# A change to a kernel

A Trainium2 kernel in Tile for eight cores. Each change is traced through the code before it is run; then its result is given, and at the end why.

## The inputs

From the reference program:

~~~python
kernel_name = 'mk_adj_resnorm_d4_adj_r2_86e9fc'
~~~

The reference program's inputs, by name, type and shape, before any split over the cores:

~~~text
x: bfloat16 [128, 64, 256]
adj: bfloat16 [128, 64, 64]
nodemask: bfloat16 [128, 64]
L0_gnn_W1: bfloat16 [512, 256]
L0_gnn_b1: bfloat16 [512]
L0_gnn_gamma: bfloat16 [512]
L0_gnn_beta: bfloat16 [512]
L0_gnn_W2: bfloat16 [256, 512]
L0_gnn_b2: bfloat16 [256]
L1_gnn_Wqk: bfloat16 [256, 512]
L1_gnn_Wv: bfloat16 [256, 256]
L2_gnn_Wq: bfloat16 [256, 256]
L2_gnn_bq: bfloat16 [256]
L2_gnn_Wk: bfloat16 [256, 256]
L2_gnn_bk: bfloat16 [256]
L2_gnn_Wv: bfloat16 [256, 256]
L2_gnn_bv: bfloat16 [256]
L2_gnn_Wo: bfloat16 [256, 256]
L2_gnn_bo: bfloat16 [256]
L3_gnn_Wqk: bfloat16 [256, 256]
L3_gnn_bqk: bfloat16 [256]
L3_gnn_Wl: bfloat16 [256, 256]
L3_gnn_bl: bfloat16 [256]
L3_gnn_Wr: bfloat16 [256, 256]
L3_gnn_Wd: bfloat16 [256, 1]
L3_gnn_bd: bfloat16 [256]
~~~

## The kernel

This version passes the check below.

~~~python
from concourse import mybir
import concourse.bass as bass
from concourse.libnrt import ArmIdentity
from concourse.kernels.custom_comms.operand import get_peer_info
F = mybir.dt.float32
B = mybir.dt.bfloat16
AF = mybir.ActivationFunctionType
OP = mybir.AluOpType
AX = mybir.AxisListType
T = 2
NT = 8
NG = NT // T
R = T * 128
EPS = 1e-5
SC2 = 2.0 * 32 ** -0.5
PA = {k.logical: k.pa for k in (ArmIdentity(i, n=128) for i in range(128))}
def peer(arm, r, back=False):
    other = PA[arm.logical - arm.logical % 8 + r]
    return get_peer_info(other, arm.pa) if back else get_peer_info(arm.pa, other)
def input_shard_spec():
    s = ("core_a", "core_b", "hbm")
    return {"x": (s, None, None), "adj": (s, None, None), "nodemask": (s, None)}
def kernel(tc, ins, outs):
    nc = tc.nc
    v, a, g, pe = nc.vector, nc.scalar, nc.gpsimd, nc.tensor
    with tc.tile_pool(name="cst", bufs=1) as cst, \
         tc.tile_pool(name="wk", bufs=1) as wk, \
         tc.tile_pool(name="ps", bufs=2, space=bass.MemoryType.PSUM) as psp:
        cur = [0]
        def P(tag=None):
            k = cur[0] if tag is None else tag
            return psp.tile([128, 512], F, name=f"ps{k}", tag=f"ps{k}")
        W = {}
        def K(shape, dt, name, tag=None):
            return wk.tile(shape, dt, name=f"{name}_{cur[0]}", tag=f"{tag or name}_{cur[0]}")
        def C(shape, dt, name):
            return cst.tile(shape, dt, name=name)
        def mm(out, l, r, s=True, e=True, **k):
            pe.matmul(out, lhsT=l, rhs=r, start=s, stop=e, **k)
        x = ins["x"][:, :, :].flatten_outer_dims()
        adj = ins["adj"][:, :, :]
        warm = C([128, 8], F, "warm")
        v.memset(warm[:], 0.0)
        a.activation(out=warm[:, 0:4], in_=warm[:, 4:8], func=AF.Tanh)
        A_bd = C([128, NT, 128], B, "A_bd")
        g.memset(A_bd[0:64, :, 64:128], 0.0)
        v.memset(A_bd[64:128, :, 0:64], 0.0)
        adjp = adj.rearrange("(t h) q k -> h q t k", h=2)
        dma = nc.sync
        dma.dma_start(A_bd[0:64, :, 0:64], adjp[0])
        dma.dma_start(A_bd[64:128, :, 64:128], adjp[1])
        def loadw(name):
            w = ins[name][:, :]
            o, i = w.shape
            t = C([128, o // 128, i], B, "n_" + name)
            dma.dma_start(t[:], w.rearrange("(c p) i -> p c i", p=128))
            return t
        def bcast(nm):
            t = C([128, 256], B, "bc_" + nm)
            src = ins[nm][:] if len(ins[nm].shape) == 1 else ins[nm][:, :].rearrange("a b -> (a b)")
            dma.dma_start(t[:], src.unsqueeze(0).to_broadcast([128, 256]))
            return t
        vec = C([128, 128], B, "vec")
        g.memset(vec[:], 0.0)
        vcol = {}
        NV = 0
        def loadv(*names):
            nonlocal NV
            for nm in names:
                n = ins[nm].shape[0] // 128
                dma.dma_start(vec[NV:NV + n, :], ins[nm][:].rearrange("(c p) -> c p", p=128))
                vcol[nm] = NV
                NV += n
        W1n = loadw("L0_gnn_W1")
        xt = C([128, NT, 256], B, "xt")
        xr = x.rearrange("(t p) d -> p t d", p=128)
        dma.dma_start(xt[:, 0:T, :], xr[:, 0:T, :])
        loadv("L0_gnn_b1", "L0_gnn_gamma", "L0_gnn_beta")
        W2n = loadw("L0_gnn_W2")
        loadv("L2_gnn_bq", "L2_gnn_bk", "L2_gnn_bv", "L3_gnn_bqk", "L3_gnn_bd")
        dma.dma_start(xt[:, T:, :], xr[:, T:, :])
        b2B = bcast("L0_gnn_b2")
        Wqk1 = loadw("L1_gnn_Wqk")
        Wv1 = loadw("L1_gnn_Wv")
        nmT = C([T, NG, 128], B, "nmT")
        dma.dma_start(nmT[:], ins["nodemask"][:, :].rearrange("(g t h) n -> t g (h n)", t=T, h=2))
        nm8 = C([128, 128], B, "nm8")
        g.memset(nm8[:], 0.0)
        dma.dma_start(nm8[0:NT, :], ins["nodemask"][:, :].rearrange("(t h) n -> t (h n)", h=2))
        W2q = loadw("L2_gnn_Wq")
        W2k = loadw("L2_gnn_Wk")
        W2v = loadw("L2_gnn_Wv")
        Aq = C([128, 16, 64], B, "Aq")
        adjq = adj.rearrange("g q k -> q g k")
        dma.dma_start(Aq[0:64], adjq)
        dma.dma_start(Aq[64:128], adjq)
        W2o = loadw("L2_gnn_Wo")
        boB0 = bcast("L2_gnn_bo")
        WdB = bcast("L3_gnn_Wd")
        W3q = loadw("L3_gnn_Wqk")
        W3l = loadw("L3_gnn_Wl")
        W3r = loadw("L3_gnn_Wr")
        blB = bcast("L3_gnn_bl")
        idf = C([128, 128], F, "idf")
        g.memset(idf[:], 0.0)
        g.affine_select(out=idf[:], in_=idf[:], compare_op=OP.not_equal, fill=1.0, base=0,
                        pattern=[[-1, 128]], channel_multiplier=1)
        I = C([128, 128], B, "I")
        g.tensor_copy(out=I[:], in_=idf[:])
        I2 = C([128, 128], B, "I2")
        g.tensor_scalar(out=I2[:], in0=idf[:], scalar1=2.0, scalar2=None, op0=OP.mult)
        ones = C([128, 128], B, "ones")
        g.memset(ones[:], 1.0)
        onesm = C([128, 128], B, "onesm")
        g.memset(onesm[:], 1.0 / 512)
        nhalf = C([128, 8], F, "nhalf")
        g.memset(nhalf[:], -0.5)
        Ib = I[:].unsqueeze(1).to_broadcast([128, NT, 128])
        H_bd = C([128, NT, 128], B, "H_bd")
        v.tensor_scalar(out=H_bd[:], in0=A_bd[:], scalar1=0.0, scalar2=None, op0=OP.not_equal)
        HT = C([128, NT, 128], B, "HT")
        ATI = C([128, NT, 2, 128], B, "ATI")
        AT = C([128, NT, 128], B, "AT")
        pc = P(0)
        for t in range(NT):
            mm(pc[:, t:t + 1], H_bd[:, t, :], ones[:, 0:1])
        for hf in range(2):
            sl = slice(hf * 4, hf * 4 + 4)
            pt = P(1 + hf)
            for t in range(4):
                mm(pt[:, t * 128:(t + 1) * 128], A_bd[:, hf * 4 + t, :], I[:])
            v.tensor_scalar(out=HT[:, sl, :].rearrange("p t c -> p (t c)"), in0=pt[:], scalar1=0.0,
                            scalar2=None, op0=OP.not_equal)
            a.activation(out=AT[:, sl, :].rearrange("p t c -> p (t c)"), in_=pt[:], func=AF.Copy)
        rB = C([128, NT], F, "rB")
        v.tensor_scalar(out=rB[:], in0=pc[:, 0:NT], scalar1=0.5, scalar2=None, op0=OP.max)
        v.reciprocal(out=rB[:], in_=rB[:])
        wcol = C([128, NT], B, "wcol")
        v.tensor_tensor(out=wcol[:], in0=AT[:, :, 0], in1=AT[:, :, 64], op=OP.add)
        HTs = C([128, NT, 128], B, "HTs")
        pd = P(3)
        Dn = C([128, NT], F, "Dn")
        Dm = C([128, NT], F, "Dm")
        G = C([128, NT, 128], B, "G")
        GT = C([128, NT, 128], B, "GT")
        for t in range(NT):
            mm(pd[:, t:t + 1], HT[:, t, :], wcol[:, t:t + 1])
        v.tensor_scalar(out=Dm[:], in0=pd[:, 0:NT], scalar1=0.0, scalar2=None, op0=OP.is_gt)
        v.tensor_scalar(out=Dn[:], in0=pd[:, 0:NT], scalar1=1e-30, scalar2=None, op0=OP.max)
        v.reciprocal(out=Dn[:], in_=Dn[:])
        v.tensor_tensor(out=Dn[:], in0=Dn[:], in1=Dm[:], op=OP.mult)
        for hf in range(2):
            sl = slice(hf * 4, hf * 4 + 4)
            v.tensor_tensor(out=HTs[:, sl, :], in0=HT[:, sl, :],
                            in1=rB[:, sl].unsqueeze(2).to_broadcast([128, 4, 128]), op=OP.mult)
            pS = P(hf)
            for t in range(4):
                mm(pS[:, t * 128:(t + 1) * 128], HTs[:, hf * 4 + t, :], HT[:, hf * 4 + t, :])
            v.tensor_tensor(out=G[:, sl, :], in0=pS[:].rearrange("p (t c) -> p t c", t=4),
                            in1=Dn[:, sl].unsqueeze(2).to_broadcast([128, 4, 128]), op=OP.mult)
            pG = P(hf)
            for t in range(4):
                mm(pG[:, t * 128:(t + 1) * 128], G[:, hf * 4 + t, :], I[:])
            a.activation(out=GT[:, sl, :].rearrange("p t c -> p (t c)"), in_=pG[:], func=AF.Copy)
        cnt = [0]
        def evac(out, in_, scale=None):
            cnt[0] += 1
            if cnt[0] % 2:
                if scale is None:
                    v.tensor_copy(out=out, in_=in_)
                else:
                    v.tensor_scalar(out=out, in0=in_, scalar1=scale, scalar2=None, op0=OP.mult)
            else:
                a.activation(out=out, in_=in_, func=AF.Copy, scale=1.0 if scale is None else scale)
        def transw(Wn, name, scale=None, dst=None, tag=3):
            oc, ni = Wn.shape[1], Wn.shape[2]
            ic = ni // 128
            WT = C([128, ic, oc * 128], B, name) if dst is None else dst
            per = 512 // (oc * 128)
            for i0 in range(0, ic, per):
                p = P(tag)
                for i in range(per):
                    for o in range(oc):
                        mm(p[:, (i * oc + o) * 128:(i * oc + o + 1) * 128],
                           Wn[:, o, (i0 + i) * 128:(i0 + i + 1) * 128], I[:])
                evac(WT[:, i0:i0 + per, :], p[:].rearrange("p (i o) -> p i o", i=per), scale)
            return WT
        pv = P(3)
        mm(pv[:, 0:128], vec[:], I[:])
        cols = C([128, NV], F, "cols")
        v.tensor_copy(out=cols[:], in_=pv[:, 0:NV])
        colsb = C([128, NV], B, "colsb")
        v.tensor_copy(out=colsb[:], in_=pv[:, 0:NV])
        colsh = C([128, NV], F, "colsh")
        v.tensor_scalar(out=colsh[:], in0=pv[:, 0:NV], scalar1=0.5, scalar2=None, op0=OP.mult)
        W1T = transw(W1n, "W1T", tag=2)
        W2T = transw(W2n, "W2T", tag=3)
        W2g = C([128, 4, 256], B, "W2g")
        gc = vcol["L0_gnn_gamma"]
        for k in range(4):
            v.tensor_scalar(out=W2g[:, k, :], in0=W2T[:, k, :], scalar1=cols[:, gc + k:gc + k + 1],
                            scalar2=None, op0=OP.mult)
        pm = P(2)
        for k in range(4):
            mm(pm[:, 0:256], onesm[:], W2g[:, k, :], k == 0, k == 3)
        W2c = C([128, 4, 257], B, "W2c")
        v.tensor_tensor(out=W2c[:, :, 0:256], in0=W2g[:], in1=pm[:, 0:256].unsqueeze(1).to_broadcast([128, 4, 256]),
                        op=OP.subtract)
        g.memset(W2c[:, :, 256:257], 1.0 / 512)
        pb = P(3)
        bc = vcol["L0_gnn_beta"]
        for k in range(4):
            mm(pb[:, 0:256], colsb[:, bc + k:bc + k + 1].to_broadcast([128, 128]), W2T[:, k, :], k == 0, k == 3)
        bwB = C([128, 256], B, "bwB")
        a.activation(out=bwB[:], in_=pb[:, 0:256], func=AF.Copy)
        def lnorm(srcs, out, t0, name):
            n = len(srcs)
            st = K([128, n, 6], F, "st")
            mv = K([128, n, 2], F, "mv")
            for t in range(n):
                v.bn_stats(out=st[:, t, :], in_=srcs[t])
            for t in range(n):
                v.bn_aggr(out=mv[:, t, :], in_=st[:, t, :])
            ve = K([128, n], F, "ve")
            rs = K([128, n], F, "rs")
            v.tensor_scalar(out=ve[:], in0=mv[:, :, 1], scalar1=EPS, scalar2=None, op0=OP.add)
            g.tensor_tensor(out=rs[:], in0=ve[:], in1=nhalf[:, 0:n], op=OP.pow)
            return mv, rs
        def apply_v(eng, out, src, mv, rs, t):
            eng.tensor_scalar(out=out, in0=src, scalar1=mv[:, t, 0:1], scalar2=rs[:, t:t + 1],
                              op0=OP.subtract, op1=OP.mult)
        def negmr(mv, rs, n):
            nm = K([128, n], F, "nmr")
            v.scalar_tensor_tensor(out=nm[:], in0=mv[:, :, 0], scalar=-1.0, in1=rs[:], op0=OP.mult, op1=OP.mult)
            return nm
        st_ = {}
        def L0(gi):
            cur[0] = gi
            yield
            cur[0] = gi
            pg = P()
            pgv = pg[:].rearrange("p (c r) -> p c r", c=2)
            for c in range(2):
                for t in range(T):
                    mm(pgv[:, c, t * 128:(t + 1) * 128], xt[:, gi * T + t, c * 128:(c + 1) * 128], GT[:, gi * T + t, :])
            GxT = K([128, 2, R], B, "GxT", "E")
            a.activation(out=GxT[:], in_=pgv, func=AF.Copy)
            h1 = K([128, 4, R], B, "h1", "A")
            sq = K([128, 4, R], B, "sq", "Bq")
            b1 = vcol["L0_gnn_b1"]
            for hp in range(2):
                yield
                cur[0] = gi
                ph = P()
                for h in range(2):
                    hc = hp * 2 + h
                    for k in range(2):
                        mm(ph[:, h * R:(h + 1) * R], W1T[:, k, hc * 128:(hc + 1) * 128], GxT[:, k, :], k == 0, k == 1)
                for h in range(2):
                    hc = hp * 2 + h
                    a.activation(out=h1[:, hc, :], in_=ph[:, h * R:(h + 1) * R], func=AF.Relu,
                                 bias=cols[:, b1 + hc:b1 + hc + 1])
                g.tensor_tensor(out=sq[:, 2 * hp:2 * hp + 2, :], in0=h1[:, 2 * hp:2 * hp + 2, :],
                                in1=h1[:, 2 * hp:2 * hp + 2, :], op=OP.mult)
            st = K([128, T, 2], F, "st0")
            pms = []
            for t in range(T):
                yield
                cur[0] = gi
                p = P()
                for k in range(4):
                    mm(p[:, 0:257], h1[:, k, t * 128:(t + 1) * 128], W2c[:, k, :], k == 0, k == 3)
                for k in range(4):
                    mm(p[:, 257:258], sq[:, k, t * 128:(t + 1) * 128], onesm[:, 0:1], k == 0, k == 3)
                v.tensor_copy(out=st[:, t, :], in_=p[:, 256:258])
                pms.append(p)
            mmn = K([128, T], F, "mmn")
            v.tensor_tensor(out=mmn[:], in0=st[:, :, 0], in1=st[:, :, 0], op=OP.mult)
            v.tensor_tensor(out=mmn[:], in0=st[:, :, 1], in1=mmn[:], op=OP.subtract)
            v.tensor_scalar(out=mmn[:], in0=mmn[:], scalar1=0.0, scalar2=EPS, op0=OP.max, op1=OP.add)
            rs = K([128, T], F, "rs0")
            g.tensor_tensor(out=rs[:], in0=mmn[:], in1=nhalf[:, 0:T], op=OP.pow)
            m = K([128, T, 256], B, "m", "Fm")
            for t in range(T):
                a.activation(out=m[:, t, :], in_=pms[t][:, 0:256], func=AF.Copy, scale=rs[:, t:t + 1])
            yield
            cur[0] = gi
            py = P()
            for t in range(T):
                o = py[:, t * 256:(t + 1) * 256]
                tt = gi * T + t
                mm(o, I2[:], xt[:, tt, :], True, False)
                mm(o, I[:], b2B[:], False, False)
                mm(o, GT[:, tt, :], bwB[:], False, False)
                mm(o, GT[:, tt, :], m[:, t, :], False, True)
            srcs = [py[:, t * 256:(t + 1) * 256] for t in range(T)]
            mv, rs = lnorm(srcs, None, 0, "0")
            yield
            cur[0] = gi
            x1 = K([128, T, 256], B, "x1")
            nm = negmr(mv, rs, T)
            for t in range(T):
                a.activation(out=x1[:, t, :], in_=srcs[t], func=AF.Identity, bias=nm[:, t:t + 1], scale=rs[:, t:t + 1])
            st_["x1", gi] = x1
        def prepL1():
            pn = P(2)
            mm(pn[:, 0:128], nm8[:], I[:])
            nmc = C([128, NT], F, "nmc")
            v.tensor_copy(out=nmc[:], in_=pn[:, 0:NT])
            g.tensor_tensor(out=ATI[:, :, 0, :], in0=AT[:], in1=nmc[:].unsqueeze(2).to_broadcast([128, NT, 128]), op=OP.mult)
            g.tensor_copy(out=ATI[:, :, 1, :], in_=Ib)
            WqT = C([128, 2, 256], B, "WqT1")
            WkT = C([128, 2, 256], B, "WkT1")
            for W, off in ((WqT, 0), (WkT, 256)):
                p = P(2)
                for i in range(2):
                    for o in range(2):
                        mm(p[:, (i * 2 + o) * 128:(i * 2 + o + 1) * 128],
                           Wqk1[:, o, off + i * 128:off + (i + 1) * 128], I[:])
                evac(W[:], p[:].rearrange("p (i o) -> p i o", i=2))
            MT = C([128, 2, 256], B, "MT")
            p = P(2)
            for dc in range(2):
                for k in range(2):
                    mm(p[:, dc * 256:(dc + 1) * 256], WkT[:, k, dc * 128:(dc + 1) * 128], WqT[:, k, :], k == 0, k == 1)
            evac(MT[:], p[:].rearrange("p (i o) -> p i o", i=2))
            st_["MT"] = MT
            for i in range(NG):
                wp = C([128, 128], F, f"wp{i}")
                g.memset(wp[:], 0.0)
                pp = C([128, 128], F, f"pp{i}")
                g.memset(pp[:], 0.0)
                st_["wp", i], st_["pp", i] = wp, pp
        def L1(gi):
            cur[0] = gi
            x1 = st_["x1", gi]
            MT, wp, pp = st_["MT"], st_["wp", gi], st_["pp", gi]
            uxs = []
            for t in range(T):
                tt = gi * T + t
                yield
                cur[0] = gi
                pu = P()
                for c in range(2):
                    mm(pu[:, c * 256:(c + 1) * 256], x1[:, t, c * 128:(c + 1) * 128],
                       ATI[:, tt, :, :].rearrange("p a b -> p (a b)"))
                ux = K([128, 2, 2, 128], B, f"ux{t}")
                a.activation(out=ux[:].rearrange("p c u n -> p (c u n)"), in_=pu[:], func=AF.Copy)
                uxs.append(ux)
            yield
            cur[0] = gi
            pr = P()
            for t in range(T):
                for c in range(2):
                    mm(pr[:, t * 256:(t + 1) * 256], uxs[t][:, c, 0, :], MT[:, c, :], c == 0, c == 1)
            for t in range(T):
                junk = K([128, 256], B, "junk", "M1")
                v.tensor_tensor_reduce(out=junk[:], in0=pr[:, t * 256:(t + 1) * 256], in1=x1[:, t, :], scale=1.0, scalar=0.0,
                                       op0=OP.mult, op1=OP.add, accum_out=wp[:, t:t + 1])
            yield
            cur[0] = gi
            pw = P()
            pe.transpose(pw[:, 0:128], wp[:], idf[:])
            wm = K([T, 2, 64], F, "wm")
            v.tensor_tensor(out=wm[:].rearrange("p a b -> p (a b)"), in0=pw[0:T, 0:128], in1=nmT[:, gi, :], op=OP.mult)
            mx = K([T, 2], F, "mx1")
            v.tensor_reduce(out=mx[:], in_=wm[:], axis=AX.X, op=OP.max)
            v.tensor_tensor(out=wm[:], in0=wm[:], in1=mx[:].unsqueeze(2).to_broadcast([T, 2, 64]), op=OP.subtract)
            ew = K([T, 2, 64], F, "ew")
            a.activation(out=ew[:], in_=wm[:], func=AF.Exp, scale=1.0 / 16)
            sm = K([T, 2], F, "sm1")
            v.tensor_reduce(out=sm[:], in_=ew[:], axis=AX.X, op=OP.add)
            v.reciprocal(out=sm[:], in_=sm[:])
            v.tensor_tensor(out=pp[0:T, :].rearrange("p (a b) -> p a b", a=2), in0=ew[:],
                            in1=sm[:].unsqueeze(2).to_broadcast([T, 2, 64]), op=OP.mult)
            yield
            cur[0] = gi
            pv1 = P()
            for t in range(T):
                for c in range(2):
                    mm(pv1[:, t * 256:(t + 1) * 256], uxs[t][:, c, 1, :], Wv1[:, c, :], c == 0, c == 1)
            yield
            cur[0] = gi
            pq = P()
            pe.transpose(pq[:, 0:128], pp[:], idf[:])
            pw_ = K([128, T], F, "pw_")
            v.tensor_copy(out=pw_[:], in_=pq[:, 0:T])
            s1 = K([128, T, 256], F, "s1", "A")
            for t in range(T):
                v.scalar_tensor_tensor(out=s1[:, t, :], in0=pv1[:, t * 256:(t + 1) * 256], scalar=pw_[:, t:t + 1], in1=x1[:, t, :],
                                       op0=OP.mult, op1=OP.add)
            srcs = [s1[:, t, :] for t in range(T)]
            mv, rs = lnorm(srcs, None, 0, "1")
            yield
            cur[0] = gi
            x2 = K([128, T, 256], B, "x2")
            for t in range(T):
                apply_v(v, x2[:, t, :], srcs[t], mv, rs, t)
            st_["x2", gi] = x2
        def prepL2():
            st_["WqT"] = transw(W2q, "WqT")
            st_["WkT"] = transw(W2k, "WkT")
            st_["WvT"] = transw(W2v, "WvT")
            WoT = transw(W2o, "WoT")
            st_["WoT"] = WoT
            p = P(3)
            bvc = vcol["L2_gnn_bv"]
            for k in range(2):
                mm(p[:, 0:256], colsb[:, bvc + k:bvc + k + 1].to_broadcast([128, 128]), WoT[:, k, :], k == 0, False)
            mm(p[:, 0:256], I[:], boB0[:], False, True)
            boB = C([128, 256], B, "boB")
            a.activation(out=boB[:], in_=p[:, 0:256], func=AF.Copy)
            st_["boB"] = boB
        def L2(gi):
            cur[0] = gi
            x2 = st_["x2", gi]
            WqT, WkT, WvT, WoT, boB = (st_[k] for k in ("WqT", "WkT", "WvT", "WoT", "boB"))
            yield
            cur[0] = gi
            px = P()
            for c in range(2):
                for t in range(T):
                    mm(px[:, c * R + t * 128:c * R + (t + 1) * 128], x2[:, t, c * 128:(c + 1) * 128], I[:])
            xT = K([128, 2, R], B, "xT2", "E")
            a.activation(out=xT[:].rearrange("p c r -> p (c r)"), in_=px[:], func=AF.Copy)
            qk = []
            for W, bn, nm in ((WqT, "L2_gnn_bq", "qT"), (WkT, "L2_gnn_bk", "kT")):
                yield
                cur[0] = gi
                p = P()
                for c in range(2):
                    for k in range(2):
                        mm(p[:, c * R:(c + 1) * R], W[:, k, c * 128:(c + 1) * 128], xT[:, k, :], k == 0, k == 1)
                q = K([128, 2, R], B, nm, {"qT": "Fm", "kT": "H"}[nm])
                b0 = vcol[bn]
                if nm == "kT":
                    v.tensor_tensor(out=q[:], in0=p[:].rearrange("p (c r) -> p c r", c=2),
                                    in1=cols[:, b0:b0 + 2].unsqueeze(2).to_broadcast([128, 2, R]), op=OP.add)
                else:
                    for c in range(2):
                        a.activation(out=q[:, c, :], in_=p[:, c * R:(c + 1) * R], func=AF.Identity,
                                     bias=cols[:, b0 + c:b0 + c + 1])
                qk.append(q)
            qT, kT = qk
            yield
            cur[0] = gi
            pvv = P()
            for t in range(T):
                for k in range(2):
                    mm(pvv[:, t * 256:(t + 1) * 256], xT[:, k, t * 128:(t + 1) * 128], WvT[:, k, :], k == 0, k == 1)
            vs = K([128, T, 8, 33], B, "vs")
            g.memset(vs[:, :, :, 32:33], 1.0)
            a.activation(out=vs[:, :, :, 0:32], in_=pvv[:].rearrange("p (t h d) -> p t h d", t=T, h=8), func=AF.Copy)
            s = K([128, 4, 2 * T, 64], B, "s", "A")
            for j0 in (0, 2):
                yield
                cur[0] = gi
                pj = [P(), P()]
                for aa in range(2):
                    for gg in range(2 * T):
                        for j in range(2):
                            r0 = 32 * (j0 + j)
                            mm(pj[j][64 * aa:64 * aa + 64, gg * 64:(gg + 1) * 64],
                               qT[r0:r0 + 32, aa, gg * 64:(gg + 1) * 64],
                               kT[r0:r0 + 32, aa, gg * 64:(gg + 1) * 64], tile_position=(r0, 64 * aa))
                for j in range(2):
                    v.tensor_tensor(out=s[:, j0 + j, :, :], in0=pj[j][:, 0:R].rearrange("p (g k) -> p g k", k=64),
                                    in1=Aq[:, gi * 2 * T:(gi + 1) * 2 * T, :], op=OP.mult)
            nb = 4 * 2 * T
            sv = s[:].rearrange("p j g k -> p (j g) k")
            m1 = K([128, nb, 32], B, "m1", "M1")
            v.tensor_tensor(out=m1[:], in0=sv[:, :, 0:32], in1=sv[:, :, 32:64], op=OP.max)
            m2 = K([128, nb, 16], B, "m2")
            v.tensor_tensor(out=m2[:], in0=m1[:, :, 0:16], in1=m1[:, :, 16:32], op=OP.max)
            nmx = K([128, 4, 2 * T], B, "nmx")
            v.tensor_reduce(out=nmx[:].rearrange("p j g -> p (j g)"), in_=m2[:], axis=AX.X, op=OP.max, negate=True)
            nme = K([128, 4, 2 * T, 64], B, "nme", "Bq")
            g.tensor_copy(out=nme[:], in_=nmx[:].unsqueeze(3).to_broadcast([128, 4, 2 * T, 64]))
            eT = K([128, T, 4, 128], B, "eT", "Cc")
            for t in range(T):
                yield
                cur[0] = gi
                p = P()
                for j in range(4):
                    o = p[:, j * 128:(j + 1) * 128]
                    mm(o, s[:, j, 2 * t:2 * t + 2, :].rearrange("p g k -> p (g k)"), I[:], True, False)
                    mm(o, nme[:, j, 2 * t:2 * t + 2, :].rearrange("p g k -> p (g k)"), I[:], False, True)
                a.activation(out=eT[:, t, :, :].rearrange("p j q -> p (j q)"), in_=p[:], func=AF.Exp, scale=SC2)
            yield
            cur[0] = gi
            pc2 = [P(), P()]
            for t in range(T):
                for j in range(4):
                    for aa in range(2):
                        for h in range(2):
                            mm(pc2[h][64 * aa:64 * aa + 64, (t * 4 + j) * 33:(t * 4 + j + 1) * 33],
                               eT[64 * h:64 * h + 64, t, j, aa * 64:(aa + 1) * 64],
                               vs[64 * h:64 * h + 64, t, 4 * aa + j, :], tile_position=(64 * h, 64 * aa))
            cn = K([128, 2, T, 128], B, "cn", "H")
            for h in range(2):
                cv = pc2[h][:, 0:T * 4 * 33].rearrange("p (n d) -> p n d", d=33)
                rc = K([128, T * 4], F, f"rc{h}")
                v.reciprocal(out=rc[:], in_=cv[:, :, 32])
                v.tensor_tensor(out=cn[:, h].rearrange("p t (j d) -> p (t j) d", d=32), in0=cv[:, :, 0:32],
                                in1=rc[:].unsqueeze(2).to_broadcast([128, T * 4, 32]), op=OP.mult)
            yield
            cur[0] = gi
            pt = P()
            for t in range(T):
                for h in range(2):
                    mm(pt[:, (t * 2 + h) * 128:(t * 2 + h + 1) * 128], cn[:, h, t, :], I[:])
            cT = K([128, T, 2, 2, 64], B, "cT")
            for t in range(T):
                a.activation(out=cT[:, t].rearrange("p a h q -> p h a q"),
                             in_=pt[:, t * 256:(t + 1) * 256].rearrange("p (h a q) -> p h a q", h=2, a=2), func=AF.Copy)
            yield
            cur[0] = gi
            po = P()
            for t in range(T):
                o = po[:, t * 256:(t + 1) * 256]
                mm(o, I[:], x2[:, t, :], True, False)
                mm(o, I[:], boB[:], False, False)
                for aa in range(2):
                    mm(o, cT[:, t, aa, :, :].rearrange("p h q -> p (h q)"), WoT[:, aa, :], False, aa == 1)
            srcs = [po[:, t * 256:(t + 1) * 256] for t in range(T)]
            mv, rs = lnorm(srcs, None, 0, "2")
            yield
            cur[0] = gi
            x3 = K([128, T, 256], B, "x3")
            nm = negmr(mv, rs, T)
            for t in range(T):
                a.activation(out=x3[:, t, :], in_=srcs[t], func=AF.Identity, bias=nm[:, t:t + 1], scale=rs[:, t:t + 1])
            st_["x3", gi] = x3
        def prepL3():
            st_["W3T"] = transw(W3q, "W3T", 0.5)
            Wlr = C([128, 2, 512], B, "Wlr")
            transw(W3l, None, 0.5, Wlr[:, :, 0:256])
            transw(W3r, None, 0.5, Wlr[:, :, 256:512])
            st_["Wlr"] = Wlr
            AT16 = C([128, NT, 128], B, "AT16")
            g.tensor_scalar(out=AT16[:], in0=AT[:], scalar1=1.0 / 16, scalar2=None, op0=OP.mult)
            st_["AT16"] = AT16
            th = C([128, 2, NT * 128], B, "th")
            bd = vcol["L3_gnn_bd"]
            for c in range(2):
                for hf in range(2):
                    p = P(3)
                    mm(p[:], WdB[:, c * 128:(c + 1) * 128], AT[:, hf * 4:hf * 4 + 4, :].rearrange("p t c -> p (t c)"))
                    a.activation(out=th[:, c, hf * 512:(hf + 1) * 512], in_=p[:], func=AF.Tanh, scale=0.5,
                                 bias=colsh[:, bd + c:bd + c + 1])
            st_["th"] = th
        def L3(gi):
            cur[0] = gi
            x3 = st_["x3", gi]
            W3T, Wlr, AT16, th = (st_[k] for k in ("W3T", "Wlr", "AT16", "th"))
            yield
            cur[0] = gi
            px = P()
            for c in range(2):
                for t in range(T):
                    mm(px[:, c * R + t * 128:c * R + (t + 1) * 128], x3[:, t, c * 128:(c + 1) * 128], I[:])
            xg = K([128, 2, R], B, "xg", "E")
            v.scalar_tensor_tensor(out=xg[:], in0=th[:, :, gi * R:(gi + 1) * R], scalar=1.0,
                                   in1=px[:].rearrange("p (c r) -> p c r", c=2), op0=OP.add, op1=OP.mult)
            yield
            cur[0] = gi
            pq = P()
            for c in range(2):
                for k in range(2):
                    mm(pq[:, c * R:(c + 1) * R], W3T[:, k, c * 128:(c + 1) * 128], xg[:, k, :], k == 0, k == 1)
            tq = K([128, 2, R], F, "tq", "Bq")
            QK = K([128, 2, R], B, "QK", "Fm")
            bq = vcol["L3_gnn_bqk"]
            for c in range(2):
                a.activation(out=tq[:, c, :], in_=pq[:, c * R:(c + 1) * R], func=AF.Tanh, scale=0.5,
                             bias=colsh[:, bq + c:bq + c + 1])
                g.tensor_scalar(out=QK[:, c, :], in0=tq[:, c, :], scalar1=0.5, scalar2=0.5, op0=OP.mult, op1=OP.add)
            zr = K([128, T, 513], B, "zr", "A")
            g.memset(zr[:, :, 256:257], 1.0)
            for t in range(T):
                yield
                cur[0] = gi
                pz = P()
                for k in range(2):
                    mm(pz[:], xg[:, k, t * 128:(t + 1) * 128], Wlr[:, k, :], k == 0, False)
                mm(pz[:, 256:512], I[:], blB[:], False, True)
                a.activation(out=zr[:, t, 0:256], in_=pz[:, 0:256], func=AF.Copy)
                a.activation(out=zr[:, t, 257:513], in_=pz[:, 256:512], func=AF.Copy)
            yield
            cur[0] = gi
            pS = P()
            for t in range(T):
                for k in range(2):
                    q = QK[:, k, t * 128:(t + 1) * 128]
                    mm(pS[:, t * 128:(t + 1) * 128], q, q, k == 0, k == 1)
            mk = K([128, T, 128], B, "mk")
            v.tensor_tensor(out=mk[:], in0=pS[:, 0:R].rearrange("p (t n) -> p t n", t=T), in1=AT16[:, gi * T:(gi + 1) * T, :],
                            op=OP.mult)
            y = K([128, T, 256], F, "y", "Cc")
            f = K([128, T, 256], F, "f", "Dd")
            ri = K([128, T], F, "ri")
            for t in range(T):
                yield
                cur[0] = gi
                p1 = P()
                mm(p1[:, 0:257], mk[:, t, :], zr[:, t, 0:257])
                v.tensor_scalar(out=ri[:, t:t + 1], in0=p1[:, 256:257], scalar1=1e-6, scalar2=None, op0=OP.add)
                v.reciprocal(out=ri[:, t:t + 1], in_=ri[:, t:t + 1])
                v.scalar_tensor_tensor(out=f[:, t, :], in0=p1[:, 0:256], scalar=ri[:, t:t + 1], in1=zr[:, t, 257:513],
                                       op0=OP.mult, op1=OP.add)
                v.scalar_tensor_tensor(out=y[:, t, :], in0=f[:, t, :], scalar=0.0, in1=x3[:, t, :],
                                       op0=OP.max, op1=OP.add)
            srcs = [y[:, t, :] for t in range(T)]
            mv, rs = lnorm(srcs, None, 0, "3")
            yield
            cur[0] = gi
            of = C([128, T, 256], B, f"of{gi}")
            for t in range(T):
                apply_v(v, of[:, t, :], srcs[t], mv, rs, t)
            ov = outs[0][:, :, :].flatten_outer_dims().rearrange("(r t p) d -> p r t d", r=8, p=128)
            sl = slice(gi * T, gi * T + T)
            big, sem = bigs[gi], cc.sems[gi]
            for arm in tc.SwitchCoreId([mybir.EngineType.Pool, mybir.EngineType.SP], n=128):
                r = arm.logical % 8
                if r:
                    to = peer(arm, 0)
                    cc.remote_dma(big[:, r - 1], of[:], remote_sem=sem, pid=to.peer_pid,
                                  routing_id=to.peer_routing_id, dma_engine_mask=to.peer_dma_mask)
                else:
                    if gi == 0:
                        cc.wait_entry_barrier(synchronizes=[b[:] for b in bigs])
                    nc.sync.dma_start(out=ov[:, 0, sl, :], in_=of[:])
                    got = sum(bin(peer(arm, q, True).peer_dma_mask).count("1") for q in range(1, 8))
                    cc.wait_inc(sem, got, acquire=[big[:]])
                    for t in range(T):
                        nc.sync.dma_start(out=ov[:, 1:8, gi * T + t, :], in_=big[:, :, t, :])
        def chain(gi):
            yield from L0(gi)
            if gi == 0:
                prepL2()
            yield from L1(gi)
            if gi == 0:
                prepL3()
            yield from L2(gi)
            yield from L3(gi)
        bigs = [C([128, 7, T, 256], B, f"big{i}") for i in range(NG)]
        with tc.collective(replica_groups=[list(range(8))], shared_outs=[b[:] for b in bigs], sems=NG) as cc:
            D = 1
            streams = [(i * D, chain(i)) for i in range(NG)]
            tick = 0
            prepL1()
            while streams:
                for st in list(streams):
                    if st[0] <= tick:
                        try:
                            next(st[1])
                        except StopIteration:
                            streams.remove(st)
                tick += 1
~~~

## The check

Each version is built for the chip and then run in the instruction-level simulator with its race detector on. The run must end, and the outputs must be finite and agree with the reference within bounds. A version can fail by a data race, a semaphore race, a deadlock, NaN or inf, wrong values, a read of memory that it has not written, or a refusal by the build. The simulator fills memory that was never written with NaN and refuses most reads of bytes that still belong to an earlier tile. Tile gives a tile its slot at its first write; tiles of one tag take their slots in the order in which the code first writes them, while other ready work may be reordered; a deadlock over slots is found when the kernel is built. The race detector takes semaphore waits and drains, with what follows from them, as order. Queue order serves between TensorE's matmuls and transposes, except in the row-tile case below; on another engine it does not order a compute instruction's write after an earlier compute instruction's read, whatever the distance. It also counts as data races, when nothing orders them, two engines on one PSUM bank and 32-partition quadrant, reads included; two matmuls from different row tiles of one tiling mode into one bank and quadrant; and two Pool instructions in which different Q7 cores both read or both write the same 16 partitions, the cores being counted from each operand's start partition. A wait on an engine's compute instruction covers its earlier compute instructions. Most reads of SBUF or PSUM bytes last written under another tensor's name are refused, padding included.

## Change 1, to the kernel above

~~~diff
--- before.py
+++ after.py
@@ -82,8 +82,8 @@
         b2B = bcast("L0_gnn_b2")
         Wqk1 = loadw("L1_gnn_Wqk")
         Wv1 = loadw("L1_gnn_Wv")
-        nmT = C([T, NG, 128], B, "nmT")
-        dma.dma_start(nmT[:], ins["nodemask"][:, :].rearrange("(g t h) n -> t g (h n)", t=T, h=2))
+        nmB = C([128, NT, 128], B, "nmB")
+        dma.dma_start(nmB[:], ins["nodemask"][:, :].rearrange("(t h) n -> t (h n)", h=2).unsqueeze(0).to_broadcast([128, NT, 128]))
         nm8 = C([128, 128], B, "nm8")
         g.memset(nm8[:], 0.0)
         dma.dma_start(nm8[0:NT, :], ins["nodemask"][:, :].rearrange("(t h) n -> t (h n)", h=2))
@@ -113,6 +113,14 @@
         g.memset(ones[:], 1.0)
         onesm = C([128, 128], B, "onesm")
         g.memset(onesm[:], 1.0 / 512)
+        onesb = C([128, 128], B, "onesb")
+        g.memset(onesb[:], 0.0)
+        g.memset(onesb[0:64, 0:64], 1.0)
+        g.memset(onesb[64:128, 64:128], 1.0)
+        Jn = C([128, 128], B, "Jn")
+        g.memset(Jn[:], -1.0 / 256)
+        IJ = C([128, 128], B, "IJ")
+        g.tensor_tensor(out=IJ[:], in0=I[:], in1=Jn[:], op=OP.add)
         nhalf = C([128, 8], F, "nhalf")
         g.memset(nhalf[:], -0.5)
         Ib = I[:].unsqueeze(1).to_broadcast([128, NT, 128])
@@ -120,6 +128,7 @@
         v.tensor_scalar(out=H_bd[:], in0=A_bd[:], scalar1=0.0, scalar2=None, op0=OP.not_equal)
         HT = C([128, NT, 128], B, "HT")
         ATI = C([128, NT, 2, 128], B, "ATI")
+        g.tensor_copy(out=ATI[:, :, 1, :], in_=Ib)
         AT = C([128, NT, 128], B, "AT")
         pc = P(0)
         for t in range(NT):
@@ -226,6 +235,15 @@
             v.tensor_scalar(out=ve[:], in0=mv[:, :, 1], scalar1=EPS, scalar2=None, op0=OP.add)
             g.tensor_tensor(out=rs[:], in0=ve[:], in1=nhalf[:, 0:n], op=OP.pow)
             return mv, rs
+        def cnorm(srcs):
+            n = len(srcs)
+            ve = K([128, n], F, "ve")
+            rs = K([128, n], F, "rs")
+            for t in range(n):
+                junk = K([128, 256], B, "junk2", "M1")
+                a.activation(out=junk[:], in_=srcs[t], func=AF.Square, scale=1.0 / 16, accum_out=ve[:, t:t + 1])
+            g.scalar_tensor_tensor(out=rs[:], in0=ve[:], scalar=EPS, in1=nhalf[:, 0:n], op0=OP.add, op1=OP.pow)
+            return rs
         def apply_v(eng, out, src, mv, rs, t):
             eng.tensor_scalar(out=out, in0=src, scalar1=mv[:, t, 0:1], scalar2=rs[:, t:t + 1],
                               op0=OP.subtract, op1=OP.mult)
@@ -258,9 +276,13 @@
                         mm(ph[:, h * R:(h + 1) * R], W1T[:, k, hc * 128:(hc + 1) * 128], GxT[:, k, :], k == 0, k == 1)
                 for h in range(2):
                     hc = hp * 2 + h
-                    a.activation(out=h1[:, hc, :], in_=ph[:, h * R:(h + 1) * R], func=AF.Relu,
-                                 bias=cols[:, b1 + hc:b1 + hc + 1])
-                g.tensor_tensor(out=sq[:, 2 * hp:2 * hp + 2, :], in0=h1[:, 2 * hp:2 * hp + 2, :],
+                    if h:
+                        v.tensor_scalar(out=h1[:, hc, :], in0=ph[:, h * R:(h + 1) * R], scalar1=cols[:, b1 + hc:b1 + hc + 1],
+                                        scalar2=0.0, op0=OP.add, op1=OP.max)
+                    else:
+                        a.activation(out=h1[:, hc, :], in_=ph[:, h * R:(h + 1) * R], func=AF.Relu,
+                                     bias=cols[:, b1 + hc:b1 + hc + 1])
+                v.tensor_tensor(out=sq[:, 2 * hp:2 * hp + 2, :], in0=h1[:, 2 * hp:2 * hp + 2, :],
                                 in1=h1[:, 2 * hp:2 * hp + 2, :], op=OP.mult)
             st = K([128, T, 2], F, "st0")
             pms = []
@@ -307,8 +329,13 @@
             mm(pn[:, 0:128], nm8[:], I[:])
             nmc = C([128, NT], F, "nmc")
             v.tensor_copy(out=nmc[:], in_=pn[:, 0:NT])
-            g.tensor_tensor(out=ATI[:, :, 0, :], in0=AT[:], in1=nmc[:].unsqueeze(2).to_broadcast([128, NT, 128]), op=OP.mult)
-            g.tensor_copy(out=ATI[:, :, 1, :], in_=Ib)
+            v.tensor_tensor(out=nmB[:], in0=nmB[:], in1=nmc[:].unsqueeze(2).to_broadcast([128, NT, 128]), op=OP.mult)
+            v.tensor_tensor(out=ATI[:, :, 0, :], in0=AT[:], in1=nmB[:], op=OP.mult)
+            ws = C([128, 2], F, "ws")
+            v.tensor_reduce(out=ws[:], in_=Wv1[:], axis=AX.X, op=OP.add)
+            v.tensor_scalar(out=ws[:], in0=ws[:], scalar1=1.0 / 256, scalar2=None, op0=OP.mult)
+            for c in range(2):
+                v.tensor_scalar(out=Wv1[:, c, :], in0=Wv1[:, c, :], scalar1=ws[:, c:c + 1], scalar2=None, op0=OP.subtract)
             WqT = C([128, 2, 256], B, "WqT1")
             WkT = C([128, 2, 256], B, "WkT1")
             for W, off in ((WqT, 0), (WkT, 256)):
@@ -361,18 +388,11 @@
             cur[0] = gi
             pw = P()
             pe.transpose(pw[:, 0:128], wp[:], idf[:])
-            wm = K([T, 2, 64], F, "wm")
-            v.tensor_tensor(out=wm[:].rearrange("p a b -> p (a b)"), in0=pw[0:T, 0:128], in1=nmT[:, gi, :], op=OP.mult)
+            wv = pw[0:T, 0:128].rearrange("p (a b) -> p a b", a=2)
             mx = K([T, 2], F, "mx1")
-            v.tensor_reduce(out=mx[:], in_=wm[:], axis=AX.X, op=OP.max)
-            v.tensor_tensor(out=wm[:], in0=wm[:], in1=mx[:].unsqueeze(2).to_broadcast([T, 2, 64]), op=OP.subtract)
-            ew = K([T, 2, 64], F, "ew")
-            a.activation(out=ew[:], in_=wm[:], func=AF.Exp, scale=1.0 / 16)
-            sm = K([T, 2], F, "sm1")
-            v.tensor_reduce(out=sm[:], in_=ew[:], axis=AX.X, op=OP.add)
-            v.reciprocal(out=sm[:], in_=sm[:])
-            v.tensor_tensor(out=pp[0:T, :].rearrange("p (a b) -> p a b", a=2), in0=ew[:],
-                            in1=sm[:].unsqueeze(2).to_broadcast([T, 2, 64]), op=OP.mult)
+            v.tensor_reduce(out=mx[:], in_=wv, axis=AX.X, op=OP.max)
+            v.tensor_tensor(out=pp[0:T, :].rearrange("p (a b) -> p a b", a=2), in0=wv,
+                            in1=mx[:].unsqueeze(2).to_broadcast([T, 2, 64]), op=OP.subtract)
             yield
             cur[0] = gi
             pv1 = P()
@@ -383,25 +403,36 @@
             cur[0] = gi
             pq = P()
             pe.transpose(pq[:, 0:128], pp[:], idf[:])
+            ew = K([128, T], B, "ew")
+            a.activation(out=ew[:], in_=pq[:, 0:T], func=AF.Exp, scale=1.0 / 16)
+            mm(pq[:, 256:256 + T], onesb[:], ew[:])
             pw_ = K([128, T], F, "pw_")
-            v.tensor_copy(out=pw_[:], in_=pq[:, 0:T])
+            v.reciprocal(out=pw_[:], in_=pq[:, 256:256 + T])
+            v.tensor_tensor(out=pw_[:], in0=pw_[:], in1=ew[:], op=OP.mult)
             s1 = K([128, T, 256], F, "s1", "A")
             for t in range(T):
                 v.scalar_tensor_tensor(out=s1[:, t, :], in0=pv1[:, t * 256:(t + 1) * 256], scalar=pw_[:, t:t + 1], in1=x1[:, t, :],
                                        op0=OP.mult, op1=OP.add)
             srcs = [s1[:, t, :] for t in range(T)]
-            mv, rs = lnorm(srcs, None, 0, "1")
+            rs = cnorm(srcs)
             yield
             cur[0] = gi
             x2 = K([128, T, 256], B, "x2")
             for t in range(T):
-                apply_v(v, x2[:, t, :], srcs[t], mv, rs, t)
+                v.tensor_scalar(out=x2[:, t, :], in0=srcs[t], scalar1=rs[:, t:t + 1], scalar2=None, op0=OP.mult)
             st_["x2", gi] = x2
         def prepL2():
             st_["WqT"] = transw(W2q, "WqT")
             st_["WkT"] = transw(W2k, "WkT")
             st_["WvT"] = transw(W2v, "WvT")
-            WoT = transw(W2o, "WoT")
+            WoT = C([128, 2, 256], B, "WoT")
+            p = P(3)
+            for i in range(2):
+                for o in range(2):
+                    q = p[:, (i * 2 + o) * 128:(i * 2 + o + 1) * 128]
+                    mm(q, W2o[:, o, i * 128:(i + 1) * 128], IJ[:], True, False)
+                    mm(q, W2o[:, 1 - o, i * 128:(i + 1) * 128], Jn[:], False, True)
+            evac(WoT[:], p[:].rearrange("p (i o) -> p i o", i=2))
             st_["WoT"] = WoT
             p = P(3)
             bvc = vcol["L2_gnn_bv"]
@@ -409,7 +440,10 @@
                 mm(p[:, 0:256], colsb[:, bvc + k:bvc + k + 1].to_broadcast([128, 128]), WoT[:, k, :], k == 0, False)
             mm(p[:, 0:256], I[:], boB0[:], False, True)
             boB = C([128, 256], B, "boB")
-            a.activation(out=boB[:], in_=p[:, 0:256], func=AF.Copy)
+            bos = C([128, 1], F, "bos")
+            v.tensor_reduce(out=bos[:], in_=p[:, 0:256], axis=AX.X, op=OP.add)
+            v.tensor_scalar(out=bos[:], in0=bos[:], scalar1=1.0 / 256, scalar2=None, op0=OP.mult)
+            v.tensor_scalar(out=boB[:], in0=p[:, 0:256], scalar1=bos[:, 0:1], scalar2=None, op0=OP.subtract)
             st_["boB"] = boB
         def L2(gi):
             cur[0] = gi
@@ -523,13 +557,12 @@
                 for aa in range(2):
                     mm(o, cT[:, t, aa, :, :].rearrange("p h q -> p (h q)"), WoT[:, aa, :], False, aa == 1)
             srcs = [po[:, t * 256:(t + 1) * 256] for t in range(T)]
-            mv, rs = lnorm(srcs, None, 0, "2")
+            rs = cnorm(srcs)
             yield
             cur[0] = gi
             x3 = K([128, T, 256], B, "x3")
-            nm = negmr(mv, rs, T)
-            for t in range(T):
-                a.activation(out=x3[:, t, :], in_=srcs[t], func=AF.Identity, bias=nm[:, t:t + 1], scale=rs[:, t:t + 1])
+            for t in range(T):
+                a.activation(out=x3[:, t, :], in_=srcs[t], func=AF.Copy, scale=rs[:, t:t + 1])
             st_["x3", gi] = x3
         def prepL3():
             st_["W3T"] = transw(W3q, "W3T", 0.5)
@@ -537,9 +570,6 @@
             transw(W3l, None, 0.5, Wlr[:, :, 0:256])
             transw(W3r, None, 0.5, Wlr[:, :, 256:512])
             st_["Wlr"] = Wlr
-            AT16 = C([128, NT, 128], B, "AT16")
-            g.tensor_scalar(out=AT16[:], in0=AT[:], scalar1=1.0 / 16, scalar2=None, op0=OP.mult)
-            st_["AT16"] = AT16
             th = C([128, 2, NT * 128], B, "th")
             bd = vcol["L3_gnn_bd"]
             for c in range(2):
@@ -552,7 +582,7 @@
         def L3(gi):
             cur[0] = gi
             x3 = st_["x3", gi]
-            W3T, Wlr, AT16, th = (st_[k] for k in ("W3T", "Wlr", "AT16", "th"))
+            W3T, Wlr, th = (st_[k] for k in ("W3T", "Wlr", "th"))
             yield
             cur[0] = gi
             px = P()
@@ -575,17 +605,15 @@
                 a.activation(out=tq[:, c, :], in_=pq[:, c * R:(c + 1) * R], func=AF.Tanh, scale=0.5,
                              bias=colsh[:, bq + c:bq + c + 1])
                 g.tensor_scalar(out=QK[:, c, :], in0=tq[:, c, :], scalar1=0.5, scalar2=0.5, op0=OP.mult, op1=OP.add)
-            zr = K([128, T, 513], B, "zr", "A")
+            zr = K([128, T, 257], B, "zr", "A")
             g.memset(zr[:, :, 256:257], 1.0)
-            for t in range(T):
-                yield
-                cur[0] = gi
-                pz = P()
+            yield
+            cur[0] = gi
+            pz = P()
+            for t in range(T):
                 for k in range(2):
-                    mm(pz[:], xg[:, k, t * 128:(t + 1) * 128], Wlr[:, k, :], k == 0, False)
-                mm(pz[:, 256:512], I[:], blB[:], False, True)
-                a.activation(out=zr[:, t, 0:256], in_=pz[:, 0:256], func=AF.Copy)
-                a.activation(out=zr[:, t, 257:513], in_=pz[:, 256:512], func=AF.Copy)
+                    mm(pz[:, t * 256:(t + 1) * 256], xg[:, k, t * 128:(t + 1) * 128], Wlr[:, k, 0:256], k == 0, k == 1)
+            a.activation(out=zr[:, :, 0:256], in_=pz[:].rearrange("p (t f) -> p t f", t=T), func=AF.Copy)
             yield
             cur[0] = gi
             pS = P()
@@ -594,22 +622,29 @@
                     q = QK[:, k, t * 128:(t + 1) * 128]
                     mm(pS[:, t * 128:(t + 1) * 128], q, q, k == 0, k == 1)
             mk = K([128, T, 128], B, "mk")
-            v.tensor_tensor(out=mk[:], in0=pS[:, 0:R].rearrange("p (t n) -> p t n", t=T), in1=AT16[:, gi * T:(gi + 1) * T, :],
+            v.tensor_tensor(out=mk[:], in0=pS[:, 0:R].rearrange("p (t n) -> p t n", t=T), in1=AT[:, gi * T:(gi + 1) * T, :],
                             op=OP.mult)
             y = K([128, T, 256], F, "y", "Cc")
-            f = K([128, T, 256], F, "f", "Dd")
+            f = K([128, T, 256], B, "f", "Dd")
             ri = K([128, T], F, "ri")
             for t in range(T):
                 yield
                 cur[0] = gi
                 p1 = P()
                 mm(p1[:, 0:257], mk[:, t, :], zr[:, t, 0:257])
-                v.tensor_scalar(out=ri[:, t:t + 1], in0=p1[:, 256:257], scalar1=1e-6, scalar2=None, op0=OP.add)
+                v.tensor_scalar(out=ri[:, t:t + 1], in0=p1[:, 256:257], scalar1=16e-6, scalar2=None, op0=OP.add)
                 v.reciprocal(out=ri[:, t:t + 1], in_=ri[:, t:t + 1])
-                v.scalar_tensor_tensor(out=f[:, t, :], in0=p1[:, 0:256], scalar=ri[:, t:t + 1], in1=zr[:, t, 257:513],
-                                       op0=OP.mult, op1=OP.add)
-                v.scalar_tensor_tensor(out=y[:, t, :], in0=f[:, t, :], scalar=0.0, in1=x3[:, t, :],
-                                       op0=OP.max, op1=OP.add)
+                a.activation(out=f[:, t, :], in_=p1[:, 0:256], func=AF.Copy, scale=ri[:, t:t + 1])
+            yield
+            cur[0] = gi
+            pf = P()
+            for t in range(T):
+                o = pf[:, t * 256:(t + 1) * 256]
+                for k in range(2):
+                    mm(o, xg[:, k, t * 128:(t + 1) * 128], Wlr[:, k, 256:512], k == 0, False)
+                mm(o, I[:], blB[:], False, False)
+                mm(o, I[:], f[:, t, :], False, True)
+                v.scalar_tensor_tensor(out=y[:, t, :], in0=o, scalar=0.0, in1=x3[:, t, :], op0=OP.max, op1=OP.add)
             srcs = [y[:, t, :] for t in range(T)]
             mv, rs = lnorm(srcs, None, 0, "3")
             yield
~~~

### Trace

1. The hunks in order.
 - Loads: `nmT` [2,4,128] becomes `nmB` [128,8,128], filled by a step-0 broadcast DMA.
 - Constants: new `onesb`, `Jn`, `IJ`, all written on Pool. The copy of `Ib` into `ATI[:, :, 1, :]` moves earlier.
 - `cnorm`: ACT Square with `accum_out`, then a Pool `scalar_tensor_tensor`; tags `ve`, `rs`, `M1`.
 - L0: odd `h` of the ReLU goes to Vector, and so does `sq`.
 - `prepL1`: `nmB` scaled in place, `ATI[:, :, 0, :]` on Vector, `Wv1` centred in place.
 - L1: softmax moved behind the transpose; `pq[:, 256:258]` is a new matmul target.
 - `prepL2`: centred `WoT` and `boB`.
 - L2: `cnorm` replaces `lnorm`.
 - L3: `AT16` goes, `zr` shrinks to 257 columns, one `pz`, new `pf`, bf16 `f`.

2. `nmB`. The source is [8,128] after the rearrange, [1,8,128] after `unsqueeze`, then [128,8,128]; a DMA source may repeat. The issuing queue and dtypes match those of `nm8`. Every partition holds nm[t, n]. `prepL1` multiplies by `nmc[k, t]`, so `ATI[k, t, 0, n]` = AT·nm[k]·nm[n]. The score of row n is linear in column n of `pu`, so nm[n] multiplies the score exactly as `nmT` did. This closes.

3. `onesb`:
`g.memset(onesb[:], 0.0)`
`g.memset(onesb[0:64, 0:64], 1.0)`
`g.memset(onesb[64:128, 64:128], 1.0)`
With cores counted from the operand's start partition, the first memset has core 4 on partitions 64–79 and core 7 on 112–127. The second has cores 0–3 on 0–63, as in the first. The third starts at partition 64, so core 0 writes 64–79, core 1 80–95, core 2 96–111 and core 3 112–127. Different cores therefore write the same 16-partition groups in the first and third memsets. The Trainium skill's GPSIMD page says that consecutive Pool instructions are no barrier between cores, and that a core starts the next instruction when its own share is done.

4. Question: does a dependency supply the wait? Memsets one and three overlap in bytes (partitions 64–127, columns 64–127), so Tile records a write-after-write edge. Whether that becomes a semaphore wait on one queue is not printed. The next instruction is `g.memset(Jn[:], -1.0 / 256)`. Its core 4 writes partitions 64–79 of another tile while core 0 may still write 64–79 of `onesb`. The two share no bytes, so no data edge joins them. The check's rule names the 16 partitions, not the bytes. By data, `IJ` depends on `Jn` and `I`, not on `onesb`. Wherever the scheduler puts the third memset, the neighbouring Pool writes (`Jn`, `nhalf`, the `ATI` copy) begin at partition 0 and cover all 128. As the rule is worded, this is a race if nothing orders them. The printed Pool instructions of the earlier code all start at partition 0, and `v.memset(A_bd[64:128, :, 0:64], 0.0)` keeps the upper half off Pool. This stays open as a finding.

5. `IJ`: I − 1/256 has diagonal 255/256, exact in bf16. For block (i, o), `W2o[:, o]` against `IJ` plus `W2o[:, 1 - o]` against `Jn` subtracts the mean over all 256 outputs. The start/stop pairs of the four blocks follow one another and do not overlap. `boB` has its mean removed from an fp32 PSUM row sum. The slot count on `ps3` is unchanged. Closes.

6. `cnorm` values. Square with scale 1/16 sums x²/256, the variance only if the mean is zero. `Wv1[:, c, :]` holds the contraction on partitions and the output on the free axis, and `ws` is the mean over that axis, so V is centred; `x1` is already normalised. `s1` has mean near zero up to bf16 rounding. In L2, `x2`, `boB` and `WoT` are all centred. Closes.

7. `cnorm` resources. `junk2` is 512 bytes under tag `M1`; `m1` is 16·32·2 = 1024. In L2, `m1` is finished at `m2`, well before `cnorm`; in L1 the earlier `junk` dies with its reduction. Two `junk2` tiles in one slot follow each other on ACT. `ve` is fp32, both columns are written before Pool reads it, and all operands are in SBUF. The Trainium skill does not say whether Pool takes `scalar_tensor_tensor`; Pool does run `pow` and two-op `tensor_scalar` in the kernel. A small build risk remains.

8. L0. ACT and Vector both read bank `ph`. Tile serialises two engines on one bank of one tensor, so no collision. Add bias then max 0 equals ReLU. `sq` reads `h1` after both writes through tracked dependencies. Closes.

9. L1 softmax. `wv` is a PSUM view and the `mx` operand is SBUF, so there is one PSUM tensor input. `pp[0:T]` gets score minus row max; the other rows stay zero. After the transpose, `ew` [128,2] is Exp of values at most 0. `mm(pq[:, 256:256 + T], onesb[:], ew[:])` sums each 64-row half; it follows the ACT read through `ew`, and clearing bits in that bank harms no open group. The reciprocal reads sums of at least 1. `pv1` and `pq` hold two slots of `ps{gi}`, and `pw` is finished by then. Closes.

10. L3. `mk` is 16 times larger in numerator and row sum, and 16e-6 keeps the ratio. `zr` columns 0–255 come from one `pz` with closed groups, and column 256 from the memset. `pf`: t=0 closes its group, Vector reads it, then t=1 starts with its flag; the bank order is Tile's and the cleared bits belong to a finished group. `blB` and `f` are added through `I`, matching the former sum. `xg` stays live in tag `E`, which has no later user in the chain. Closes.

11. Space: `nmB` adds 1 KiB net and the three constants 768 bytes; `AT16` frees 2 KiB and `zr` about 1 KiB per chain. No growth.

12. Weighing. The arithmetic, slots and banks close. The upper-half `g.memset(onesb[64:128, 64:128], 1.0)` puts cores 0–3 on partitions that cores 4–7 write in neighbouring Pool instructions, and for `Jn` no data dependency exists. The rule as worded counts that as a data race when nothing orders it; what remains uncertain is whether the build adds an order of its own. Pool's `scalar_tensor_tensor` ranks second. The forecast is a data race.

Verdict before the run: it fails with a data race (chance of passing: 40 in 100).

### Result

The version was refused by the build.

~~~text
ValueError: I-828: Engine Pool is invalid for TensorScalarPtr instruction. Must be DVE. A scalar_tensor_tensor runs only on the Vector engine (DVE), and the compiler refuses the program. Use nc.vector.scalar_tensor_tensor
~~~

## Trying a fix

Step 7 left this risk open: I-828 refuses the Pool `scalar_tensor_tensor` in `cnorm`, the only one issued from Pool. A repair must keep add, then pow; `lnorm`'s Vector add and Pool `tensor_tensor` pow already build. Step 3's separate core overlap on `onesb` is mended too, by a Vector memset.

~~~diff
--- before.py
+++ after.py
@@ -117,5 +117,5 @@
         g.memset(onesb[:], 0.0)
         g.memset(onesb[0:64, 0:64], 1.0)
-        g.memset(onesb[64:128, 64:128], 1.0)
+        v.memset(onesb[64:128, 64:128], 1.0)
         Jn = C([128, 128], B, "Jn")
         g.memset(Jn[:], -1.0 / 256)
@@ -243,5 +243,6 @@
                 junk = K([128, 256], B, "junk2", "M1")
                 a.activation(out=junk[:], in_=srcs[t], func=AF.Square, scale=1.0 / 16, accum_out=ve[:, t:t + 1])
-            g.scalar_tensor_tensor(out=rs[:], in0=ve[:], scalar=EPS, in1=nhalf[:, 0:n], op0=OP.add, op1=OP.pow)
+            v.tensor_scalar(out=ve[:], in0=ve[:], scalar1=EPS, scalar2=None, op0=OP.add)
+            g.tensor_tensor(out=rs[:], in0=ve[:], in1=nhalf[:, 0:n], op=OP.pow)
             return rs
         def apply_v(eng, out, src, mv, rs, t):
~~~

Both instruction forms in `cnorm` stand in `lnorm`, with the same shapes and dtypes, and no tile is added. The in-place add waits for ACT's accumulator columns through tracked dependencies. The upper block of `onesb` is written by Vector after Pool's zero fill, so every printed Pool memset starts at partition 0. What remains is a fault that the refusal hid: the accumulating Square, or the bf16 error of the centred weights. Neither looks likely, so a pass is expected. Chance of passing: 85 in 100.

The patched version passed the check.

The run confirms that the build accepts the patched version and that it passes; it was not run on a chip. The patch cures the refusal, with the fused add and `pow` split and the add given to Vector. The refusal did not need the move of `onesb[64:128, 64:128]` to Vector. A fault there is not proven. The printed code shows no other place to mend.

## Why change 1 failed

The message itself gives the rule: a `scalar_tensor_tensor` runs only on the Vector engine. Before the change each such call, the small one in `negmr` included, was made on `v`, and `lnorm` gave Pool a plain `tensor_tensor` with `pow`. The patched version computes the same (ve + EPS)^−0.5 in two steps, so it cures the fault.

On a chip. The build refuses this version, so no program exists and nothing reaches a chip.

The trace in hindsight. Step 7 quoted the right instruction but left it as "a small build risk", because `pow` and a two-op `tensor_scalar` already run on Pool there. Those are other instructions. In the earlier kernel every `scalar_tensor_tensor` is on `v`, while Pool gets `tensor_tensor`, `tensor_scalar`, `tensor_copy`, `memset` and `affine_select`. The change was the first to put this form on Pool, which deserved first rank, since a refusal by the build comes before any race.

Steps 3 and 4 made the forecast from `g.memset(onesb[64:128, 64:128], 1.0)`. The core count is right: cores 0–3 there, cores 4–7 in a memset that starts at partition 0. Step 12 forecast the race while leaving open whether the build adds an order of its own. The refusal came before any simulation, and the patched version puts that memset on Vector, so neither run settles whether the check would have reported the pair.

Step 11 gave no full sum, and none was needed. One of its figures is wrong: `zr` shares the tag `A` slot of its chain with `h1` and `s`, which take 2048 bytes each, so cutting `zr` from 2052 to 1028 bytes frees only 4 bytes before padding. In each chain `f`, which has tag `Dd` to itself and goes from fp32 to bf16, frees 1 KiB, and the removed `wm` with the smaller `ew` frees nearly another 1 KiB. The conclusion of no growth still holds.

To carry over. When a change moves or adds an instruction form on an engine, check whether the passing code ever issues that exact form on that engine; `scalar_tensor_tensor` is accepted on the Vector engine only, though Pool takes `tensor_tensor` with `pow`.
